# Reworked split-operand layout and loading for the scores, with a rescheduled attention pipeline and an earlier start to the tail

A Trainium2 kernel in raw Bass, reviewed for correctness before it was run.

## The reference

~~~python
import numpy as np
import jax
import jax.numpy as jnp
def _softmax(x, axis=-1):
    return jax.nn.softmax(x, axis=axis)
def _gelu(x):
    return jax.nn.gelu(x, approximate=True)
def _silu(x):
    return jax.nn.silu(x)
def _sigmoid(x):
    return jax.nn.sigmoid(x)
def _layernorm(x, axis=-1, eps=1e-05):
    m = jnp.mean(x, axis=axis, keepdims=True)
    v = jnp.var(x, axis=axis, keepdims=True)
    return (x - m) / jnp.sqrt(v + eps)
def _scatter_add(tgt, idx, src, axis=0):
    return tgt.at[idx].add(src)
def _segment_sum(src, seg, n):
    return jax.ops.segment_sum(src, seg, n)
kernel_name = 'mk_vit_tower_d1_tok_img1024_r4_cdf952'
def setup_inputs(seed: int=0):
    np.random.seed(seed)
    _w = jnp.asarray
    def _rec_inputs():
        import jax
        import jax.numpy as jnp
        _rk = jax.random.key(seed)
        x = jax.random.uniform(jax.random.fold_in(_rk, 1), (16, 3, 256, 256), jnp.float32, 0.0, 1)
        return x
    x = _rec_inputs()
    def _L0_tok_setup():
        import jax, jax.numpy as jnp
        import numpy as np
        _GRAY_W = (0.2989, 0.587, 0.114)
        key = jax.random.key(seed)
        x = jax.random.uniform(key, (32, 3, 256, 256), dtype=jnp.float32)
        sx = jnp.array([[-3.0, 0.0, 3.0], [-10.0, 0.0, 10.0], [-3.0, 0.0, 3.0]], dtype=jnp.float32)
        scharr = jnp.stack([sx, sx.T])[:, None, :, :]
        return {'x': x, 'scharr': scharr}
    _L0_tok_all = _L0_tok_setup()
    _L0_tok_in = {k: v for k, v in _L0_tok_all.items() if k in ('scharr',)}
    del _L0_tok_all
    def _L0_attn_setup():
        import math
        import jax, jax.numpy as jnp
        import numpy as np
        D_MODEL = 256
        N_HEADS = 16
        D_K = D_MODEL // N_HEADS
        D_C = 64
        B, S = (2, 512)
        key = jax.random.key(seed)
        ks = jax.random.split(key, 7)
        sd = lambda fan_in: 1.0 / math.sqrt(fan_in)
        return {'x': jax.random.normal(ks[0], (B, S, D_MODEL), dtype=jnp.float32), 'W_dq': jax.random.uniform(ks[1], (D_MODEL, D_C), minval=-sd(D_MODEL), maxval=sd(D_MODEL), dtype=jnp.float32), 'W_uq': jax.random.uniform(ks[2], (D_C, N_HEADS * D_K), minval=-sd(D_C), maxval=sd(D_C), dtype=jnp.float32), 'W_dkv': jax.random.uniform(ks[3], (D_MODEL, D_C), minval=-sd(D_MODEL), maxval=sd(D_MODEL), dtype=jnp.float32), 'W_uk': jax.random.uniform(ks[4], (D_C, N_HEADS * D_K), minval=-sd(D_C), maxval=sd(D_C), dtype=jnp.float32), 'W_uv': jax.random.uniform(ks[5], (D_C, N_HEADS * D_K), minval=-sd(D_C), maxval=sd(D_C), dtype=jnp.float32), 'W_o': jax.random.uniform(ks[6], (N_HEADS * D_K, D_MODEL), minval=-sd(N_HEADS * D_K), maxval=sd(N_HEADS * D_K), dtype=jnp.float32)}
    _L0_attn_all = _L0_attn_setup()
    _L0_attn_in = {k: v for k, v in _L0_attn_all.items() if k in ('W_dq', 'W_uq', 'W_dkv', 'W_uk', 'W_uv', 'W_o')}
    del _L0_attn_all
    def _L0_ffn_setup():
        import jax, jax.numpy as jnp
        import numpy as np
        key = jax.random.key(seed)
        kx, kw = jax.random.split(key)
        x = jax.random.normal(kx, (32, 1024, 256), dtype=jnp.float32)
        weight = jax.random.normal(kw, (256, 256), dtype=jnp.float32) * 0.01
        return {'x': x, 'weight': weight}
    _L0_ffn_all = _L0_ffn_setup()
    _L0_ffn_in = {k: v for k, v in _L0_ffn_all.items() if k in ('weight',)}
    del _L0_ffn_all
    return {'x': x, 'L0_tok_scharr': _L0_tok_in['scharr'], 'L0_attn_W_dq': _L0_attn_in['W_dq'], 'L0_attn_W_uq': _L0_attn_in['W_uq'], 'L0_attn_W_dkv': _L0_attn_in['W_dkv'], 'L0_attn_W_uk': _L0_attn_in['W_uk'], 'L0_attn_W_uv': _L0_attn_in['W_uv'], 'L0_attn_W_o': _L0_attn_in['W_o'], 'L0_ffn_weight': _L0_ffn_in['weight']}
def reference(x, L0_tok_scharr, L0_attn_W_dq, L0_attn_W_uq, L0_attn_W_dkv, L0_attn_W_uk, L0_attn_W_uv, L0_attn_W_o, L0_ffn_weight):
    import jax
    import jax.numpy as jnp
    def _L0_tok_ref(x, scharr):
        import jax, jax.numpy as jnp
        import numpy as np
        _GRAY_W = (0.2989, 0.587, 0.114)
        w = jnp.asarray(_GRAY_W, dtype=x.dtype)
        gray = jnp.einsum('bchw,c->bhw', x, w)[:, None]
        edges = jax.lax.conv_general_dilated(gray, scharr, window_strides=(1, 1), padding='SAME', dimension_numbers=('NCHW', 'OIHW', 'NCHW'))
        abs_edges = jnp.sqrt(jnp.square(edges))
        edge = abs_edges.sum(axis=1) / 2
        return edge
    def _L0_attn_ref(x, W_dq, W_uq, W_dkv, W_uk, W_uv, W_o):
        import math
        import jax, jax.numpy as jnp
        import numpy as np
        D_MODEL = 256
        N_HEADS = 16
        D_K = D_MODEL // N_HEADS
        D_C = 64
        B, S = (2, 512)
        Bx, Sx, _ = x.shape
        c_q = x @ W_dq
        Q = (c_q @ W_uq).reshape(Bx, Sx, N_HEADS, D_K)
        c_kv = x @ W_dkv
        K = (c_kv @ W_uk).reshape(Bx, Sx, N_HEADS, D_K)
        V = (c_kv @ W_uv).reshape(Bx, Sx, N_HEADS, D_K)
        scores = jnp.einsum('bqhd,bkhd->bhqk', Q, K) / math.sqrt(D_K)
        causal = jnp.tril(jnp.ones((Sx, Sx), dtype=bool))
        scores = jnp.where(causal, scores, -jnp.inf)
        attn = jax.nn.softmax(scores, axis=-1)
        out = jnp.einsum('bhqk,bkhd->bqhd', attn, V).reshape(Bx, Sx, N_HEADS * D_K)
        return out @ W_o
    def _L0_ffn_ref(x, weight):
        import jax, jax.numpy as jnp
        import numpy as np
        b_weight = jnp.sign(weight)
        return jnp.einsum('bsi,oi->bso', x, b_weight)
    h = _L0_tok_ref(x, L0_tok_scharr)
    h = h + _L0_attn_ref(_layernorm(h, axis=-1), L0_attn_W_dq, L0_attn_W_uq, L0_attn_W_dkv, L0_attn_W_uk, L0_attn_W_uv, L0_attn_W_o)
    h = h + _L0_ffn_ref(_layernorm(h, axis=-1), L0_ffn_weight)
    return h
_drawn_inputs = setup_inputs
def setup_inputs(seed=0):
    import zlib
    import numpy as np
    out = dict(_drawn_inputs(seed))
    spreads = {}
    factors = {'L0_attn_W_dq': 8.0, 'L0_attn_W_uq': 8.0, 'L0_attn_W_uk': 8.0}
    for name, (base, spread) in spreads.items():
        noise = np.random.default_rng([zlib.crc32(name.encode()), seed]).standard_normal(out[name].shape)
        drawn = base * np.exp(spread * noise) if base else spread * noise
        out[name] = jnp.asarray(drawn.astype(out[name].dtype))
    for name, factor in factors.items():
        out[name] = (out[name] * factor).astype(out[name].dtype)
    return out
~~~

## The kernel before

This version passed the check below.

Parts that the change does not touch are left out, as marked.

~~~python
import concourse.bass as bass
from concourse import mybir
from contextlib import ExitStack
F32 = mybir.dt.float32
BF16 = mybir.dt.bfloat16
ALU = mybir.AluOpType
ACT = mybir.ActivationFunctionType
AX = mybir.AxisListType
P = 128
IMAGES = 16
CH = 3
S = 256
D = 256
T = S // P
DC = 64
H = 16
DK = D // H
GRAY = (0.2989, 0.587, 0.114)
EPS = 1e-5
TAPS = 3
FILTERS = 2
RB = 32
NB = S // RB
RI = RB + TAPS - 1
KC = TAPS * RI
W2 = D + 2
PARTS = 3
SLOTS = 8
SLOTS_OF_PART = (slice(1, 5, 3), slice(2, 6, 3), slice(0, 8, 7))
COPIES = ((1, 3), (5, 6))
RUN = 3
KQ = 2 * RUN * DK
KM = KQ + PARTS
G = 4
NG = H // G
HALF = H // T
VW = 32
MASK = -3.0e38
SCALE = DK ** -0.5
def held(count):
    return max(count, 0) if isinstance(count, int) else count
class At:
    def __init__(self, j, u, off):
        self.n = 2 * j + (u + off)
        self.slot = (u + off) % 2
        self.turn = j + ((u + off) // 2 + 1)
        self.live = not isinstance(self.n, int) or 0 <= self.n < IMAGES
def steps(engine, step, ahead, behind, first=None, last=None):
    first = -ahead if first is None else first
    last = IMAGES - 1 + behind if last is None else last
    lo = (behind + 3) // 2 * 2
    hi = (IMAGES - ahead) // 2 * 2
    for k in range(first, lo):
        step(k // 2, k % 2)
    if last >= hi:
# ... lines 56 to 60 left out
def build(nc, x, scharr, w_dq, w_uq, w_dkv, w_uk, w_uv, w_o, w_ffn, out):
    gray_dram = nc.dram_tensor("gray_padded", [IMAGES, S + 2, W2], F32, kind="Internal").ap()
    parts_dram = nc.dram_tensor("qk_parts", [IMAGES, SLOTS, T, P, S], BF16, kind="Internal").ap()
    attn_dram = nc.dram_tensor("attn_scratch", [IMAGES, S, D], F32, kind="Internal").ap()
    with ExitStack() as ctx:
        def sb(name, shape, dt=F32):
            return ctx.enter_context(nc.sbuf_tensor(name, shape, dt))
        def sem(name):
            return ctx.enter_context(nc.semaphore(name))
# ... lines 70 to 83 left out
        bank = ctx.enter_context(nc.psum_tensor("bank", [P, 8, 512], F32))
# ... lines 85 to 185 left out
        v_done = sem("v_done")
        v_copied = sem("v_copied")
        part0_done = sem("part0_done")
        rest_done = sem("rest_done")
        part1_done = sem("part1_done")
        part2_done = sem("part2_done")
        copies_done = sem("copies_done")
        st_in = [[sem(f"st_in{s}{h}") for h in range(2)] for s in range(2)]
        v_ready = sem("v_ready")
        row_in = [sem(f"row_in{h}") for h in range(2)]
        hi_done = sem("hi_done")
        lo_done = sem("lo_done")
        max_hi_done = sem("max_hi_done")
        max_lo_done = sem("max_lo_done")
        k0_done = sem("k0_done")
        k1_done = sem("k1_done")
        capped = sem("capped")
        exp0_done = sem("exp0_done")
        exp1_done = sem("exp1_done")
        o_done = sem("o_done")
        o_copied = sem("o_copied")
        cut = [sem(f"cut{i}") for i in range(4)]
        mt_done = sem("mt_done")
        mt_copied = sem("mt_copied")
        ot_done = sem("ot_done")
        recip_done = sem("recip_done")
        attn_done = sem("attn_done")
        attn_out = sem("attn_out")
        a_in = [sem(f"a_in{s}") for s in range(2)]
# ... lines 215 to 231 left out
        def _(sp):
            def load_x(a):
                sp.dma_start(x_sb[:, a.slot, :, :, :],
                             x[bass.ds(a.n, 1)].rearrange("a c (t p) w -> p (a c) t w", p=P)
                             ).then_inc(x_in[a.slot], 16)
            def front(j, u):
                later, ahead, done = At(j, u, 4), At(j, u, 2), At(j, u, -3)
                if done.live:
                    sp.wait_ge(part2_done, done.n + 1)
                    sp.sem_inc(passed[0])
                    sp.wait_ge(copies_done, 2 * (done.n + 1))
                    sp.dma_start(parts_dram[bass.ds(done.n, 1)].rearrange("a c t p s -> p (a c t) s"),
                                 parts[:, done.slot, :, :, :].rearrange("p c t s -> p (c t) s")
                                 ).then_inc(parts_out[done.slot], 16)
                if ahead.live:
                    image = ahead.n * ((S + 2) * W2)
                    starts = [image + dx if isinstance(image, int) else sp.snap(image + dx)
                              for dx in range(TAPS)]
                    sp.wait_ge(gray_done, ahead.n + 1)
                    sp.sem_inc(passed[0])
                    sp.dma_start(gray_dram[bass.ds(ahead.n, 1), 1:S + 1, :]
                                 .rearrange("a (t p) w -> p (a t) w", p=P),
                                 gray[:, ahead.slot, :, :]).then_inc(gray_out[ahead.slot], 16)
                    if later.live:
                        load_x(later)
                    sp.wait_ge(filters_done, held(T * (ahead.n - 1)))
                    sp.sem_inc(passed[0])
                    sp.wait_ge(gray_out[ahead.slot], 16 * ahead.turn)
                    sp.sem_inc(passed[0])
                    if isinstance(ahead.n, int) and ahead.n < 2:
                        sp.wait_ge(edges_out, 32)
                        sp.wait_ge(padded, 3)
                    for dx in range(TAPS):
                        sp.dma_start(rows[dx * RI:(dx + 1) * RI, ahead.slot, :, :],
                                     bass.AP(gray_dram.tensor, starts[dx],
                                             [[W2, RI], [RB * W2, NB], [1, D]])
                                     ).then_inc(rows_in[ahead.slot], 16)
            block_of_slot = T * P * S
            def load_operands(a, hf):
                image = a.n * (SLOTS * block_of_slot)
                for st, run, first, stride in ((q_st, 0, 0, 1), (q_st, 1, 1, 1), (k_st, 0, 4, 0), (k_st, 1, 5, 1)):
                    start = image + (first * block_of_slot + hf * P * S)
                    start = start if isinstance(start, int) else sp.snap(start)
                    sp.dma_start(st[run * RUN * DK:(run + 1) * RUN * DK, a.slot, hf * HALF:(hf + 1) * HALF, :],
                                 bass.AP(parts_dram.tensor, start,
                                         [[stride * block_of_slot, RUN], [HALF * S, DK], [1, HALF * S]])
                                 ).then_inc(st_in[a.slot][hf], 16)
            def rows_of_max(a, hf):
                sp.wait_ge(mt_copied, 2 * a.n + hf + 1)
                sp.sem_inc(passed[0])
                sp.dma_start(q_st[KQ:KM, a.slot, hf * HALF:(hf + 1) * HALF, :],
                             max_rows[:, :]).then_inc(row_in[hf], 16)
            def attention(j, u):
                ahead, here, done, past = At(j, u, 1), At(j, u, 0), At(j, u, -1), At(j, u, -2)
                if done.live:
                    rows_of_max(done, 1)
                if ahead.live and not (isinstance(ahead.n, int) and ahead.n < 1):
                    sp.wait_ge(k1_done, held(NG * (ahead.n - 2) + 2))
                    sp.sem_inc(passed[0])
                    load_operands(ahead, 0)
                if here.live:
                    rows_of_max(here, 0)
                if past.live:
                    sp.wait_ge(attn_done, T * (past.n + 1))
                    sp.dma_start(attn_dram[bass.ds(past.n, 1)].rearrange("a (t p) d -> p (a t) d", p=P),
                                 attn[:, :, :]).then_inc(attn_out, 16)
                if ahead.live and not (isinstance(ahead.n, int) and ahead.n < 1):
                    sp.wait_ge(k1_done, held(NG * (ahead.n - 1)))
                    sp.sem_inc(passed[0])
                    load_operands(ahead, 1)
            def tail(j, u):
                ahead, done = At(j, u, 2), At(j, u, -1)
                if ahead.live:
                    sp.wait_ge(at_done, held(ahead.n - 1))
                    if isinstance(ahead.n, int):
                        sp.wait_ge(attn_out, 16 * IMAGES if ahead.n >= 2 else 16 * (ahead.n + 3))
                    sp.dma_start(a_sb[:, ahead.slot, :, :],
                                 attn_dram[bass.ds(ahead.n, 1)].rearrange("a (t p) d -> p (a t) d", p=P)
                                 ).then_inc(a_in[ahead.slot], 16)
                if done.live:
                    sp.wait_ge(z_done, done.n + 1)
                    sp.dma_start(out[bass.ds(done.n, 1)].rearrange("a (t p) d -> p (a t) d", p=P),
                                 z[:, done.slot, :, :]).then_inc(z_out[done.slot], 16)
            load_x(At(0, 0, 0))
            load_x(At(0, 1, 0))
            sp.wait_ge(padded, 1)
            for dx in range(TAPS):
                sp.dma_start(taps[dx * RI:(dx + 1) * RI, :, :].unsqueeze(3),
                             bass.AP(scharr.tensor, scharr.offset + dx,
                                     [[0, RI], [TAPS * TAPS, FILTERS], [TAPS, TAPS], [1, 1]]),
                             allow_slow_non_contiguous=True).then_inc(taps_in, 16)
# ... lines 323 to 326 left out
            sp.dma_start(raw_k[DC:2 * DC, :], w_uk).then_inc(up_in, 16)
            sp.dma_start(w_c[:, :, 0:DC], w_dq.rearrange("(t p) c -> p t c", p=P)).then_inc(weights_in, 16)
            sp.dma_start(w_c[:, :, DC:2 * DC], w_dkv.rearrange("(t p) c -> p t c", p=P)).then_inc(weights_in, 16)
            sp.dma_start(w_v[DC:2 * DC, :], w_uv).then_inc(weights_in, 16)
            sp.dma_start(raw_w, w_ffn.rearrange("(t p) i -> p t i", p=P)).then_inc(ffn_in, 16)
            sp.dma_start(w_out[:, :, :], w_o.rearrange("(t p) n -> p t n", p=P)).then_inc(weights_in, 16)
            steps(sp, front, 4, 3, first=-2, last=IMAGES)
            sp.wait_ge(parts_out[0], 16)
            load_operands(At(0, 0, 0), 0)
            load_operands(At(0, 0, 0), 1)
            for k in (IMAGES + 1, IMAGES + 2):
                front(k // 2, k % 2)
            for s in range(2):
                sp.wait_ge(parts_out[s], 16 * IMAGES // 2)
            steps(sp, attention, 1, 2, first=0)
            steps(sp, tail, 2, 1)
            sp.wait_ge(attn_out, 16 * IMAGES)
            for s in range(2):
                sp.wait_ge(z_out[s], 16 * IMAGES // 2)
        @block.gpsimd
        def _(pool):
            pool.memset(neg_max[:, :, :], 0.0).then_inc(padded, 1)
# ... lines 349 to 354 left out
            pool.memset(gray[:, :, :, W2 - 1:W2], 0.0).then_inc(bordered, 1)
            pool.memset(ident[:, :], 0.0).then_inc(cleared, 1)
            pool.memset(ident_bf[:, :], 0.0).then_inc(cleared, 1)
            pool.memset(mask_qk[:, :, :], 0.0).then_inc(cleared, 1)
            pool.memset(mask_kq[:, :, :], 0.0).then_inc(cleared, 1)
            pool.memset(cap_kq[:, :], -MASK).then_inc(cleared, 1)
            pool.wait_ge(zeroed, 1)
            for dx in range(TAPS):
                if dx:
                    pool.wait_ge(drawn, dx)
                pool.affine_select(out=diag, in_=diag, compare_op=ALU.not_equal, fill=1.0,
                                   base=-dx * RI, pattern=[[-1, TAPS], [-1, RB]],
                                   channel_multiplier=1).then_inc(drawn, 1)
            pool.wait_ge(cleared, 5)
            for m in (ident, ident_bf):
                pool.affine_select(out=m[:, :], in_=m[:, :], compare_op=ALU.not_equal, fill=1.0, base=0,
# ... lines 371 to 375 left out
            pool.affine_select(out=cap_kq[:, :], in_=cap_kq[:, :], compare_op=ALU.is_ge, fill=MASK,
                               base=0, pattern=[[1, P]], channel_multiplier=-1).then_inc(drawn, 1)
            def front(j, u):
                done = At(j, u, -2)
                if done.live:
                    pool.wait_ge(part1_done, done.n + 1)
                    pool.tensor_tensor(parts[:, done.slot, SLOTS_OF_PART[2], :, :], rest[:, :, :, :],
                                       parts[:, done.slot, SLOTS_OF_PART[1], :, :],
                                       ALU.subtract).then_inc(part2_done, 1)
            def cut_max(a, hf):
                k = 2 * a.n + hf + 1
                heads = slice(hf * HALF, (hf + 1) * HALF)
                pool.wait_ge(max_hi_done, NG * a.n + 2 * hf + 2)
                pool.wait_ge(max_lo_done, NG * a.n + 2 * hf + 2)
                pool.wait_ge(mt_done, held(k - 1))
                pool.sem_inc(passed[1])
# ... lines 392 to 399 left out
                pool.tensor_tensor(max_parts[:, :, 2, :], max_rest[:, :, :], max_parts[:, :, 1, :],
                                   ALU.subtract).then_inc(cut[3], 1)
            def attention(j, u):
                here, done = At(j, u, 0), At(j, u, -1)
                if done.live:
                    cut_max(done, 1)
                if here.live:
                    cut_max(here, 0)
                    pool.wait_ge(o_done, held(NG * (here.n - 1)))
                    pool.sem_inc(passed[1])
                    for t in range(T):
                        last = pool.tensor_copy(v_now[:, here.slot, t, :, 0:DK],
                                                v_all[:, bass.ds(here.n, 1), t, :]
                                                .rearrange("p a (h d) -> p (a h) d", d=DK))
                    last.then_inc(v_ready, 1)
            steps(pool, front, 0, 2)
            pool.wait_ge(band_ready, 1)
            pool.wait_ge(up_ready, 1)
            pool.wait_ge(edges_out, 32)
            pool.memset(v_now[:, :, :, :, DK:VW], 1.0).then_inc(ones_set, 1)
            pool.wait_ge(ones_set, 1)
            pool.memset(k_st[KQ:KM, :, :, :], 1.0).then_inc(ones_set, 1)
            pool.wait_ge(v_copied, IMAGES)
            pool.wait_ge(ones_set, 2)
            steps(pool, attention, 0, 1)
        @block.scalar
        def _(act):
            def front(j, u):
                ahead, here, done, past = At(j, u, 2), At(j, u, 0), At(j, u, -1), At(j, u, -2)
                if here.live:
# ... lines 430 to 436 left out
                if ahead.live:
                    act.wait_ge(x_in[ahead.slot], 16 * ahead.turn)
                    act.wait_ge(gray_out[ahead.slot], held(16 * (ahead.turn - 1)))
                    nc.scalar.activation(gray[:, ahead.slot, :, 1:D + 1], x_sb[:, ahead.slot, 0, :, :],
                                         ACT.Copy, scale=GRAY[0]).then_inc(red_done, 1)
# ... lines 442 to 444 left out
                if past.live:
                    act.wait_ge(qk_done, past.n + 1)
                    act.wait_ge(parts_out[past.slot], held(16 * (past.turn - 1)))
                    nc.scalar.copy(parts[:, past.slot, SLOTS_OF_PART[0], :, :], ps_qk[:, :, :, :]
                                   ).then_inc(part0_done, 1)
                if done.live:
# ... lines 451 to 453 left out
                if past.live:
                    act.wait_ge(v_done, past.n + 1)
                    nc.scalar.copy(v_all[:, bass.ds(past.n, 1), :, :].rearrange("p a t d -> p (a t) d"),
                                   ps_v).then_inc(v_copied, 1)
            def copy_max_rows(a, hf):
                act.wait_ge(mt_done, 2 * a.n + hf + 1)
                if hf:
                    act.wait_ge(row_in[0], 16 * (a.n + 1))
                else:
                    act.wait_ge(row_in[1], held(16 * a.n))
                nc.scalar.copy(max_rows[:, :], ps_mt[0:PARTS * HALF, 0:S]).then_inc(mt_copied, 1)
            def attention(j, u):
                here, done, past = At(j, u, 0), At(j, u, -1), At(j, u, -2)
                for g in range(NG):
                    at = NG * done.n + g
                    if g == 3 and here.live:
                        copy_max_rows(here, 0)
                    if done.live:
                        act.wait_ge(k0_done, at + 1)
                        act.wait_ge(o_done, held(at - NG + 1))
                        nc.scalar.activation(probs[:, g, :, 0:S], ps_k0, ACT.Exp,
                                             scale=SCALE).then_inc(exp0_done, 1)
                    if g == 0 and done.live:
                        copy_max_rows(done, 1)
                    if done.live:
                        act.wait_ge(capped, at + 1)
                        nc.scalar.activation(probs[:, g, :, S:S + P], ps_k1, ACT.Exp,
                                             scale=SCALE).then_inc(exp1_done, 1)
                    late = done if g >= 2 else past
                    if late.live:
                        lg = (g - 2) % NG
                        act.wait_ge(o_done, NG * late.n + lg + 1)
                        if lg == 0:
                            act.wait_ge(ot_done, held(T * (late.n - 1)))
                        nc.scalar.copy(o_un[:, late.slot, lg, :], ps_o).then_inc(o_copied, 1)
            def tail(j, u):
                ahead, here, done = At(j, u, 1), At(j, u, 0), At(j, u, -1)
                if done.live:
# ... lines 492 to 502 left out
            steps(act, front, 2, 2)
            act.wait_ge(gray_done, IMAGES)
            act.wait_ge(filters_done, T * IMAGES)
            steps(act, attention, 0, 2)
            act.wait_ge(sign_ready, 1)
            steps(act, tail, 1, 1)
        @block.vector
        def _(dve):
# ... lines 511 to 542 left out
            def front(j, u):
# ... lines 544 to 569 left out
                if here.live:
# ... lines 571 to 574 left out
                    for t in range(T):
                        nc.vector.tensor_scalar(xn[:, t, :], h_all[:, bass.ds(here.n, 1), t, :]
                                                .rearrange("p a d -> p (a d)"),
                                                mv[:, t, 0:1], rstd[:, t:t + 1],
                                                ALU.subtract, ALU.mult).then_inc(xn_done, 1)
                if past.live:
                    p0, p1 = (parts[:, past.slot, s, :, :] for s in SLOTS_OF_PART[:2])
                    dve.wait_ge(part0_done, past.n + 1)
                    dve.wait_ge(part2_done, held(past.n))
                    nc.vector.tensor_tensor(rest[:, :, :, :], ps_qk[:, :, :, :], p0,
                                            ALU.subtract).then_inc(rest_done, 1)
                    nc.vector.tensor_copy(parts[:, past.slot, COPIES[0][1], :, :],
                                          parts[:, past.slot, COPIES[0][0], :, :]).then_inc(copies_done, 1)
                    dve.wait_ge(rest_done, past.n + 1)
                    nc.vector.tensor_copy(p1, rest[:, :, :, :]).then_inc(part1_done, 1)
                    dve.wait_ge(part1_done, past.n + 1)
                    nc.vector.tensor_copy(parts[:, past.slot, COPIES[1][1], :, :],
                                          parts[:, past.slot, COPIES[1][0], :, :]).then_inc(copies_done, 1)
            def normalize(a, t):
                k = T * a.n + t + 1
                o = ps_m.rearrange("p (h d) -> p h d", d=VW)
                dve.wait_ge(ot_done, k)
                nc.vector.reciprocal(recip[:, t, :], o[:, :, DK]).then_inc(recip_done, 1)
                dve.wait_ge(recip_done, k)
                dve.wait_ge(attn_out, held(16 * a.n))
                nc.vector.tensor_tensor(attn[:, t, :].rearrange("p (h d) -> p h d", d=DK), o[:, :, 0:DK],
                                        recip[:, t, :].unsqueeze(2).to_broadcast([P, H, DK]),
                                        ALU.mult).then_inc(attn_done, 1)
            def attention(j, u):
                here, done, past = At(j, u, 0), At(j, u, -1), At(j, u, -2)
                for g in range(NG):
                    at = NG * here.n + g
                    heads = slice(g * G, (g + 1) * G)
                    if g == 3 and past.live:
                        normalize(past, 1)
                    if here.live:
                        if g % 2 == 0:
                            dve.wait_ge(cut[1], held(2 * here.n - 1 + g // 2))
                        dve.wait_ge(hi_done, at + 1)
                        nc.vector.tensor_reduce(neg_max[:, 1, heads], ps_hi, AX.X, ALU.max,
                                                negate=True).then_inc(max_hi_done, 1)
                    if g == 2 and past.live:
                        normalize(past, 0)
                    if here.live:
                        dve.wait_ge(lo_done, at + 1)
                        nc.vector.tensor_reduce(neg_max[:, 0, heads], ps_lo, AX.X, ALU.max,
                                                negate=True).then_inc(max_lo_done, 1)
                    if done.live:
                        dve.wait_ge(k1_done, NG * done.n + g + 1)
                        nc.vector.tensor_tensor(ps_k1, ps_k1,
                                                cap_kq[:, :].unsqueeze(1).to_broadcast([P, G, P]),
                                                ALU.min).then_inc(capped, 1)
            def tail(j, u):
                here, done = At(j, u, 0), At(j, u, -1)
                if here.live:
                    dve.wait_ge(proj_done, here.n + 1)
                    dve.wait_ge(z_done, held(here.n - 1))
                    nc.vector.tensor_tensor(y[:, here.slot, :, :], ps_y[here.slot],
                                            h_all[:, bass.ds(here.n, 1), :, :]
                                            .rearrange("p a t d -> p (a t) d"), ALU.add).then_inc(y_done, 1)
                    dve.wait_ge(y_done, here.n + 1)
                    dve.sem_inc(passed[2])
                    for t in range(T):
                        nc.vector.bn_stats(stats[:, t, :], y[:, here.slot, t, :]).then_inc(stats2_done, 1)
                    for t in range(T):
                        dve.wait_ge(stats2_done, T * here.n + t + 1)
                        dve.sem_inc(passed[2])
                        nc.vector.bn_aggr(mv[:, t, :], stats[:, t, :]).then_inc(mv2_done, 1)
                    dve.wait_ge(mv2_done, T * (here.n + 1))
# ... lines 644 to 652 left out
                if done.live:
                    dve.wait_ge(ffn_done, done.n + 1)
                    dve.wait_ge(z_out[done.slot], held(16 * (done.turn - 1)))
                    nc.vector.tensor_tensor(z[:, done.slot, :, :], ps_z[done.slot],
                                            y[:, done.slot, :, :], ALU.add).then_inc(z_done, 1)
# ... lines 658 to 668 left out
        def _(pe):
            def turn(dst, src, done):
                for c in range(T):
                    for t in range(T):
# ... lines 673 to 675 left out
            def filters(here, t):
# ... lines 677 to 681 left out
                last.then_inc(filters_done, 1)
            def front(j, u):
                here, done, past = At(j, u, 0), At(j, u, -1), At(j, u, -2)
                if here.live:
                    pe.wait_ge(rows_in[here.slot], 3 * 16 * here.turn)
                    for t in range(T):
                        pe.wait_ge(abs_done, held(T * (here.n - 1) + t + 1))
# ... lines 689 to 693 left out
                if past.live:
                    pe.wait_ge(c_copied, past.n + 1)
                    pe.wait_ge(rest_done, held(past.n))
                    for i, w in enumerate((w_q, w_k)):
                        for t in range(T):
                            last = nc.tensor.matmul(ps_qk[:, i, t, :],
                                                    w[:, t, :, :].rearrange("p d h -> p (d h)"),
                                                    c_t[:, past.slot, :], start=True, stop=True)
                    last.then_inc(qk_done, 1)
                if done.live:
                    pe.wait_ge(xt_copied, done.n + 1)
                    for c in range(T):
                        last = nc.tensor.matmul(ps_c, w_c[:, c, :], xn_t[:, c, :],
                                                start=(c == 0), stop=(c == T - 1))
                    last.then_inc(c_done, 1)
                if past.live:
                    pe.wait_ge(v_copied, held(past.n))
                    for t in range(T):
                        last = nc.tensor.matmul(ps_v[:, t, :], c_t[:, past.slot, t * P:(t + 1) * P], w_v[:, :],
                                                start=True, stop=True)
                    last.then_inc(v_done, 1)
            two = G // 2
            def hi_scores(a, g):
                at = NG * a.n + g
                q = q_st[0:KQ, a.slot, :, :]
                k = k_st[0:KQ, a.slot, :, :]
                if g % 2 == 0:
                    pe.wait_ge(st_in[a.slot][g // 2], 4 * 16 * a.turn)
                pe.wait_ge(max_hi_done, held(at))
                for b in range(2):
                    for i in range(two):
                        hh = g * G + b * two + i
                        nc.tensor.matmul(ps_hi[:, b * two + i, :], q[:, hh, P:S], k[:, hh, :],
                                         start=(i == 0), stop=False, skip_group_check=True)
                    last = nc.tensor.matmul(ps_hi[:, b * two:(b + 1) * two, P:S], ident_bf[:, :],
                                            mask_qk[:, 0:two, :], start=False, stop=True,
                                            skip_group_check=True)
                last.then_inc(hi_done, 1)
            def lo_scores(a, g):
                q = q_st[0:KQ, a.slot, :, :]
                k = k_st[0:KQ, a.slot, :, :]
                pe.wait_ge(max_lo_done, held(NG * a.n + g))
                for i in range(G):
                    hh = g * G + i
                    nc.tensor.matmul(ps_lo[:, i, :], q[:, hh, 0:P], k[:, hh, 0:P],
                                     start=(i == 0), stop=False, skip_group_check=True)
                nc.tensor.matmul(ps_lo[:, :, :], ident_bf[:, :], mask_qk[:, :, :], start=False, stop=True,
                                 skip_group_check=True).then_inc(lo_done, 1)
            def key_scores(a, g):
                at = NG * a.n + g
                q = q_st[0:KM, a.slot, :, :]
                k = k_st[0:KM, a.slot, :, :]
# ... lines 746 to 758 left out
                for i in range(G):
                    hh = g * G + i
                    last = nc.tensor.matmul(ps_k1[:, i, :], k[:, hh, P:S], q[:, hh, P:S],
                                            start=True, stop=True)
                last.then_inc(k1_done, 1)
            def values(a, g):
                at = NG * a.n + g
                if g == 0:
                    pe.wait_ge(v_ready, a.n + 1)
                pe.wait_ge(exp1_done, at + 1)
                pe.wait_ge(o_copied, held(at))
                for i in range(G):
                    nc.tensor.matmul(ps_o[i * VW:(i + 1) * VW, :], v_now[:, a.slot, 0, g * G + i, :],
                                     probs[:, g, i, 0:S], start=True, stop=False, skip_group_check=True)
                for i in range(G):
                    last = nc.tensor.matmul(ps_o[i * VW:(i + 1) * VW, P:S], v_now[:, a.slot, 1, g * G + i, :],
                                            probs[:, g, i, S:S + P], start=False, stop=True,
                                            skip_group_check=True)
                last.then_inc(o_done, 1)
            def turn_max(a, hf):
                pe.wait_ge(cut[3], 2 * a.n + hf + 1)
                pe.wait_ge(mt_copied, held(2 * a.n + hf))
                for t in range(T):
                    last = nc.tensor.transpose(ps_mt[0:PARTS * HALF, t * P:(t + 1) * P],
                                               max_parts[:, t, :, :].rearrange("p c h -> p (c h)"),
                                               ident_bf[:, :])
                last.then_inc(mt_done, 1)
            def turn_output(a, t):
                for g in range(NG):
                    last = nc.tensor.transpose(ps_m[:, g * P:(g + 1) * P],
                                               o_un[:, a.slot, g, t * P:(t + 1) * P], ident[:, :])
                last.then_inc(ot_done, 1)
            def attention(j, u):
                here, done, past = At(j, u, 0), At(j, u, -1), At(j, u, -2)
                for g in range(NG):
                    if here.live:
                        hi_scores(here, g)
                        if g == 3:
                            pe.wait_ge(attn_done, held(T * (here.n - 1)))
                            turn_max(here, 0)
                        lo_scores(here, g)
                    if g == 2 and past.live:
                        if done.live:
                            pe.wait_ge(mt_copied, 2 * (done.n + 1))
                        pe.wait_ge(attn_done, held(T * past.n))
                        pe.wait_ge(o_copied, NG * (past.n + 1))
                        turn_output(past, 0)
                    if done.live:
                        key_scores(done, g)
                    if g == 0 and done.live:
                        turn_max(done, 1)
                    late = done if g >= 2 else past
                    if late.live:
                        values(late, (g - 2) % NG)
                    if g == 2 and past.live:
                        pe.wait_ge(attn_done, T * past.n + 1)
                        turn_output(past, 1)
            def product(dst, src_t, w, done):
                for t in range(T):
                    for c in range(T):
                        last = nc.tensor.matmul(dst[:, t, :], src_t[:, c, t * P:(t + 1) * P], w[:, c, :],
                                                start=(c == 0), stop=(c == T - 1))
                last.then_inc(done, 1)
            def tail(j, u):
# ... lines 823 to 827 left out
                if done.live:
                    pe.wait_ge(yn_done, T * (done.n + 1))
                    pe.wait_ge(yt_copied, held(done.n - 1))
                    turn(ps_yt[done.slot], yn, yt_done)
                if ahead.live:
                    pe.wait_ge(a_in[ahead.slot], 16 * ahead.turn)
                    pe.wait_ge(at_copied, held(ahead.n - 1))
                    turn(ps_at[ahead.slot], a_sb[:, ahead.slot, :, :], at_done)
                if done.live:
                    pe.wait_ge(yt_copied, done.n + 1)
                    pe.wait_ge(z_done, held(done.n - 1))
                    product(ps_z[done.slot], yn_t, w_sign, ffn_done)
            pe.wait_ge(drawn, TAPS + 5)
            pe.wait_ge(band_ready, 1)
            pe.wait_ge(compared, 2)
            turn(ps_w, signs, turned)
            pe.wait_ge(up_ready, 1)
            pe.wait_ge(weights_in, 4 * 16)
            steps(pe, front, 0, 2)
            pe.wait_ge(xt_copied, IMAGES)
            pe.wait_ge(abs_done, T * IMAGES)
            pe.wait_ge(c_copied, IMAGES)
            pe.wait_ge(ones_set, 2)
            pe.wait_ge(rest_done, IMAGES)
            pe.wait_ge(v_copied, IMAGES)
            pe.wait_ge(sign_ready, 1)
            steps(pe, attention, 0, 2)
            pe.wait_ge(max_lo_done, NG * IMAGES)
            pe.wait_ge(exp1_done, NG * IMAGES)
            pe.wait_ge(o_copied, NG * IMAGES)
            pe.wait_ge(attn_done, T * IMAGES)
            steps(pe, tail, 1, 1)
_INS = ['x', 'L0_tok_scharr', 'L0_attn_W_dq', 'L0_attn_W_uq', 'L0_attn_W_dkv', 'L0_attn_W_uk',
        'L0_attn_W_uv', 'L0_attn_W_o', 'L0_ffn_weight']
def kernel(**inputs):
    import numpy as _np
    import concourse.bacc as _bacc
# ... lines 865 to 868 left out
    for name in _INS:
        a = _np.ascontiguousarray(inputs[name])
        arrays[f"in_{name}"] = a
        args.append(nc.dram_tensor(f"in_{name}", a.shape, _mybir.dt.from_np(a.dtype), kind="ExternalInput").ap())
    out = nc.dram_tensor("out_dram", (IMAGES, S, D), F32, kind="ExternalOutput").ap()
# ... lines 874 to 877 left out
~~~

## The change

The change stores each bf16 part of Q and K once, six slots instead of eight, and forms the six hi/lo products with three paired strided loads per operand, so the Vector engine no longer makes duplicate copies. It loads image 0's operands sooner and sets the constant rows of `k_st` at start-up. Inside attention it moves the max transposes, the output transposes and the normalisations to slots where their inputs are already ready. The tail's first two loads and transposes may overlap the last image's normalisation.

~~~diff
--- before.py
+++ after.py
@@ -24,13 +24,14 @@
 RI = RB + TAPS - 1
 KC = TAPS * RI
 W2 = D + 2
 PARTS = 3
-SLOTS = 8
-SLOTS_OF_PART = (slice(1, 5, 3), slice(2, 6, 3), slice(0, 8, 7))
-COPIES = ((1, 3), (5, 6))
-RUN = 3
-KQ = 2 * RUN * DK
+SLOTS = 2 * PARTS
+SLOTS_OF_PART = (slice(0, 5, 4), slice(1, 6, 4), slice(2, 4))
+PRODUCTS = 6
+FROM_Q = ((0, 0), (1, 0), (0, 2))
+FROM_K = ((4, 1), (4, 1), (3, 1))
+KQ = PRODUCTS * DK
 KM = KQ + PARTS
 G = 4
 NG = H // G
 HALF = H // T
@@ -188,9 +189,8 @@
         part0_done = sem("part0_done")
         rest_done = sem("rest_done")
         part1_done = sem("part1_done")
         part2_done = sem("part2_done")
-        copies_done = sem("copies_done")
         st_in = [[sem(f"st_in{s}{h}") for h in range(2)] for s in range(2)]
         v_ready = sem("v_ready")
         row_in = [sem(f"row_in{h}") for h in range(2)]
         hi_done = sem("hi_done")
@@ -238,9 +238,8 @@
                 later, ahead, done = At(j, u, 4), At(j, u, 2), At(j, u, -3)
                 if done.live:
                     sp.wait_ge(part2_done, done.n + 1)
                     sp.sem_inc(passed[0])
-                    sp.wait_ge(copies_done, 2 * (done.n + 1))
                     sp.dma_start(parts_dram[bass.ds(done.n, 1)].rearrange("a c t p s -> p (a c t) s"),
                                  parts[:, done.slot, :, :, :].rearrange("p c t s -> p (c t) s")
                                  ).then_inc(parts_out[done.slot], 16)
                 if ahead.live:
@@ -268,15 +267,16 @@
                                      ).then_inc(rows_in[ahead.slot], 16)
             block_of_slot = T * P * S
             def load_operands(a, hf):
                 image = a.n * (SLOTS * block_of_slot)
-                for st, run, first, stride in ((q_st, 0, 0, 1), (q_st, 1, 1, 1), (k_st, 0, 4, 0), (k_st, 1, 5, 1)):
-                    start = image + (first * block_of_slot + hf * P * S)
-                    start = start if isinstance(start, int) else sp.snap(start)
-                    sp.dma_start(st[run * RUN * DK:(run + 1) * RUN * DK, a.slot, hf * HALF:(hf + 1) * HALF, :],
-                                 bass.AP(parts_dram.tensor, start,
-                                         [[stride * block_of_slot, RUN], [HALF * S, DK], [1, HALF * S]])
-                                 ).then_inc(st_in[a.slot][hf], 16)
+                for st, pairs in ((q_st, FROM_Q), (k_st, FROM_K)):
+                    for i, (first, stride) in enumerate(pairs):
+                        start = image + (first * block_of_slot + hf * P * S)
+                        start = start if isinstance(start, int) else sp.snap(start)
+                        sp.dma_start(st[i * 2 * DK:(i + 1) * 2 * DK, a.slot, hf * HALF:(hf + 1) * HALF, :],
+                                     bass.AP(parts_dram.tensor, start,
+                                             [[stride * block_of_slot, 2], [HALF * S, DK], [1, HALF * S]])
+                                     ).then_inc(st_in[a.slot][hf], 16)
             def rows_of_max(a, hf):
                 sp.wait_ge(mt_copied, 2 * a.n + hf + 1)
                 sp.sem_inc(passed[0])
                 sp.dma_start(q_st[KQ:KM, a.slot, hf * HALF:(hf + 1) * HALF, :],
@@ -290,16 +290,16 @@
                     sp.sem_inc(passed[0])
                     load_operands(ahead, 0)
                 if here.live:
                     rows_of_max(here, 0)
+                if ahead.live and not (isinstance(ahead.n, int) and ahead.n < 1):
+                    sp.wait_ge(k1_done, held(NG * (ahead.n - 1)))
+                    sp.sem_inc(passed[0])
+                    load_operands(ahead, 1)
                 if past.live:
                     sp.wait_ge(attn_done, T * (past.n + 1))
                     sp.dma_start(attn_dram[bass.ds(past.n, 1)].rearrange("a (t p) d -> p (a t) d", p=P),
                                  attn[:, :, :]).then_inc(attn_out, 16)
-                if ahead.live and not (isinstance(ahead.n, int) and ahead.n < 1):
-                    sp.wait_ge(k1_done, held(NG * (ahead.n - 1)))
-                    sp.sem_inc(passed[0])
-                    load_operands(ahead, 1)
             def tail(j, u):
                 ahead, done = At(j, u, 2), At(j, u, -1)
                 if ahead.live:
                     sp.wait_ge(at_done, held(ahead.n - 1))
@@ -311,8 +311,9 @@
                 if done.live:
                     sp.wait_ge(z_done, done.n + 1)
                     sp.dma_start(out[bass.ds(done.n, 1)].rearrange("a (t p) d -> p (a t) d", p=P),
                                  z[:, done.slot, :, :]).then_inc(z_out[done.slot], 16)
+            LAST_X = IMAGES - 4
             load_x(At(0, 0, 0))
             load_x(At(0, 1, 0))
             sp.wait_ge(padded, 1)
             for dx in range(TAPS):
@@ -329,18 +330,21 @@
             sp.dma_start(w_c[:, :, DC:2 * DC], w_dkv.rearrange("(t p) c -> p t c", p=P)).then_inc(weights_in, 16)
             sp.dma_start(w_v[DC:2 * DC, :], w_uv).then_inc(weights_in, 16)
             sp.dma_start(raw_w, w_ffn.rearrange("(t p) i -> p t i", p=P)).then_inc(ffn_in, 16)
             sp.dma_start(w_out[:, :, :], w_o.rearrange("(t p) n -> p t n", p=P)).then_inc(weights_in, 16)
-            steps(sp, front, 4, 3, first=-2, last=IMAGES)
+            steps(sp, front, 4, 3, first=-2, last=LAST_X)
             sp.wait_ge(parts_out[0], 16)
             load_operands(At(0, 0, 0), 0)
             load_operands(At(0, 0, 0), 1)
-            for k in (IMAGES + 1, IMAGES + 2):
+            for k in range(LAST_X + 1, IMAGES + 3):
                 front(k // 2, k % 2)
             for s in range(2):
                 sp.wait_ge(parts_out[s], 16 * IMAGES // 2)
-            steps(sp, attention, 1, 2, first=0)
-            steps(sp, tail, 2, 1)
+            steps(sp, attention, 1, 2, first=0, last=IMAGES)
+            for k in (-2, -1):
+                tail(k // 2, k % 2)
+            attention((IMAGES + 1) // 2, (IMAGES + 1) % 2)
+            steps(sp, tail, 2, 1, first=0)
             sp.wait_ge(attn_out, 16 * IMAGES)
             for s in range(2):
                 sp.wait_ge(z_out[s], 16 * IMAGES // 2)
         @block.gpsimd
@@ -357,8 +361,11 @@
             pool.memset(ident_bf[:, :], 0.0).then_inc(cleared, 1)
             pool.memset(mask_qk[:, :, :], 0.0).then_inc(cleared, 1)
             pool.memset(mask_kq[:, :, :], 0.0).then_inc(cleared, 1)
             pool.memset(cap_kq[:, :], -MASK).then_inc(cleared, 1)
+            pool.wait_ge(cleared, 5)
+            pool.memset(k_st[KQ:KM, :, :, :], 1.0).then_inc(ones_set, 1)
+            pool.wait_ge(ones_set, 1)
             pool.wait_ge(zeroed, 1)
             for dx in range(TAPS):
                 if dx:
                     pool.wait_ge(drawn, dx)
@@ -416,10 +423,8 @@
             pool.wait_ge(band_ready, 1)
             pool.wait_ge(up_ready, 1)
             pool.wait_ge(edges_out, 32)
             pool.memset(v_now[:, :, :, :, DK:VW], 1.0).then_inc(ones_set, 1)
-            pool.wait_ge(ones_set, 1)
-            pool.memset(k_st[KQ:KM, :, :, :], 1.0).then_inc(ones_set, 1)
             pool.wait_ge(v_copied, IMAGES)
             pool.wait_ge(ones_set, 2)
             steps(pool, attention, 0, 1)
         @block.scalar
@@ -465,17 +470,17 @@
             def attention(j, u):
                 here, done, past = At(j, u, 0), At(j, u, -1), At(j, u, -2)
                 for g in range(NG):
                     at = NG * done.n + g
-                    if g == 3 and here.live:
-                        copy_max_rows(here, 0)
                     if done.live:
                         act.wait_ge(k0_done, at + 1)
                         act.wait_ge(o_done, held(at - NG + 1))
                         nc.scalar.activation(probs[:, g, :, 0:S], ps_k0, ACT.Exp,
                                              scale=SCALE).then_inc(exp0_done, 1)
                     if g == 0 and done.live:
                         copy_max_rows(done, 1)
+                    if g == 2 and here.live:
+                        copy_max_rows(here, 0)
                     if done.live:
                         act.wait_ge(capped, at + 1)
                         nc.scalar.activation(probs[:, g, :, S:S + P], ps_k1, ACT.Exp,
                                              scale=SCALE).then_inc(exp1_done, 1)
@@ -582,15 +587,10 @@
                     dve.wait_ge(part0_done, past.n + 1)
                     dve.wait_ge(part2_done, held(past.n))
                     nc.vector.tensor_tensor(rest[:, :, :, :], ps_qk[:, :, :, :], p0,
                                             ALU.subtract).then_inc(rest_done, 1)
-                    nc.vector.tensor_copy(parts[:, past.slot, COPIES[0][1], :, :],
-                                          parts[:, past.slot, COPIES[0][0], :, :]).then_inc(copies_done, 1)
                     dve.wait_ge(rest_done, past.n + 1)
                     nc.vector.tensor_copy(p1, rest[:, :, :, :]).then_inc(part1_done, 1)
-                    dve.wait_ge(part1_done, past.n + 1)
-                    nc.vector.tensor_copy(parts[:, past.slot, COPIES[1][1], :, :],
-                                          parts[:, past.slot, COPIES[1][0], :, :]).then_inc(copies_done, 1)
             def normalize(a, t):
                 k = T * a.n + t + 1
                 o = ps_m.rearrange("p (h d) -> p h d", d=VW)
                 dve.wait_ge(ot_done, k)
@@ -605,17 +605,15 @@
                 for g in range(NG):
                     at = NG * here.n + g
                     heads = slice(g * G, (g + 1) * G)
                     if g == 3 and past.live:
-                        normalize(past, 1)
+                        normalize(past, 0)
                     if here.live:
                         if g % 2 == 0:
                             dve.wait_ge(cut[1], held(2 * here.n - 1 + g // 2))
                         dve.wait_ge(hi_done, at + 1)
                         nc.vector.tensor_reduce(neg_max[:, 1, heads], ps_hi, AX.X, ALU.max,
                                                 negate=True).then_inc(max_hi_done, 1)
-                    if g == 2 and past.live:
-                        normalize(past, 0)
                     if here.live:
                         dve.wait_ge(lo_done, at + 1)
                         nc.vector.tensor_reduce(neg_max[:, 0, heads], ps_lo, AX.X, ALU.max,
                                                 negate=True).then_inc(max_lo_done, 1)
@@ -623,8 +621,10 @@
                         dve.wait_ge(k1_done, NG * done.n + g + 1)
                         nc.vector.tensor_tensor(ps_k1, ps_k1,
                                                 cap_kq[:, :].unsqueeze(1).to_broadcast([P, G, P]),
                                                 ALU.min).then_inc(capped, 1)
+                    if g == 3 and past.live:
+                        normalize(past, 1)
             def tail(j, u):
                 here, done = At(j, u, 0), At(j, u, -1)
                 if here.live:
                     dve.wait_ge(proj_done, here.n + 1)
@@ -717,9 +717,9 @@
                 at = NG * a.n + g
                 q = q_st[0:KQ, a.slot, :, :]
                 k = k_st[0:KQ, a.slot, :, :]
                 if g % 2 == 0:
-                    pe.wait_ge(st_in[a.slot][g // 2], 4 * 16 * a.turn)
+                    pe.wait_ge(st_in[a.slot][g // 2], PRODUCTS * 16 * a.turn)
                 pe.wait_ge(max_hi_done, held(at))
                 for b in range(2):
                     for i in range(two):
                         hh = g * G + b * two + i
@@ -792,28 +792,27 @@
                 here, done, past = At(j, u, 0), At(j, u, -1), At(j, u, -2)
                 for g in range(NG):
                     if here.live:
                         hi_scores(here, g)
-                        if g == 3:
-                            pe.wait_ge(attn_done, held(T * (here.n - 1)))
-                            turn_max(here, 0)
                         lo_scores(here, g)
-                    if g == 2 and past.live:
-                        if done.live:
-                            pe.wait_ge(mt_copied, 2 * (done.n + 1))
-                        pe.wait_ge(attn_done, held(T * past.n))
-                        pe.wait_ge(o_copied, NG * (past.n + 1))
-                        turn_output(past, 0)
                     if done.live:
                         key_scores(done, g)
                     if g == 0 and done.live:
+                        pe.wait_ge(attn_done, held(T * (done.n - 1)))
                         turn_max(done, 1)
+                    if g == 2 and here.live:
+                        turn_max(here, 0)
+                    if g == 3 and past.live:
+                        pe.wait_ge(attn_done, T * past.n + 1)
+                        turn_output(past, 1)
                     late = done if g >= 2 else past
                     if late.live:
                         values(late, (g - 2) % NG)
                     if g == 2 and past.live:
-                        pe.wait_ge(attn_done, T * past.n + 1)
-                        turn_output(past, 1)
+                        pe.wait_ge(mt_copied, 2 * (past.n + 2) + 1 if here.live else 2 * IMAGES)
+                        pe.wait_ge(attn_done, held(T * past.n))
+                        pe.wait_ge(o_copied, NG * (past.n + 1))
+                        turn_output(past, 0)
             def product(dst, src_t, w, done):
                 for t in range(T):
                     for c in range(T):
                         last = nc.tensor.matmul(dst[:, t, :], src_t[:, c, t * P:(t + 1) * P], w[:, c, :],
@@ -835,8 +834,10 @@
                     turn(ps_at[ahead.slot], a_sb[:, ahead.slot, :, :], at_done)
                 if done.live:
                     pe.wait_ge(yt_copied, done.n + 1)
                     pe.wait_ge(z_done, held(done.n - 1))
+                    if isinstance(done.n, int) and done.n == 0:
+                        pe.wait_ge(attn_done, T * IMAGES)
                     product(ps_z[done.slot], yn_t, w_sign, ffn_done)
             pe.wait_ge(drawn, TAPS + 5)
             pe.wait_ge(band_ready, 1)
             pe.wait_ge(compared, 2)
@@ -846,17 +847,16 @@
             steps(pe, front, 0, 2)
             pe.wait_ge(xt_copied, IMAGES)
             pe.wait_ge(abs_done, T * IMAGES)
             pe.wait_ge(c_copied, IMAGES)
-            pe.wait_ge(ones_set, 2)
+            pe.wait_ge(ones_set, 1)
             pe.wait_ge(rest_done, IMAGES)
             pe.wait_ge(v_copied, IMAGES)
             pe.wait_ge(sign_ready, 1)
             steps(pe, attention, 0, 2)
             pe.wait_ge(max_lo_done, NG * IMAGES)
             pe.wait_ge(exp1_done, NG * IMAGES)
             pe.wait_ge(o_copied, NG * IMAGES)
-            pe.wait_ge(attn_done, T * IMAGES)
             steps(pe, tail, 1, 1)
 _INS = ['x', 'L0_tok_scharr', 'L0_attn_W_dq', 'L0_attn_W_uq', 'L0_attn_W_dkv', 'L0_attn_W_uk',
         'L0_attn_W_uv', 'L0_attn_W_o', 'L0_ffn_weight']
 def kernel(**inputs):
~~~

## The check

The check is the build for the chip, then a run in the instruction-level simulator with its race detector on. The run must end, and the outputs must be finite and agree with the reference within bounds. The ways it can end:

A. it passes
B. a data race: two accesses to the same memory (SBUF, PSUM or DRAM) that nothing orders, a PSUM bank conflict among them
C. a semaphore race: a wait that different increments can meet, or an increment or clear that is not ordered with a wait and can change what the wait sees
D. deadlock or hang: instructions wait on each other for ever, whether the build finds the cycle, the simulator stops, or the run times out
E. NaN or inf turns up in an output or on the way
F. wrong values: finite, but they differ from the reference by more than the check allows
G. a read of memory that was never written or still holds another tile's data, or an access out of bounds
H. the build refuses the kernel: no space, an operand or instruction that the hardware rules do not allow, or a check of the builder such as low-precision accumulation
I. the chip stops the program with an error

## The review, before the run

**Operand layout.** `SLOTS_OF_PART` gives slots 0,4 to part 0, slots 1,5 to part 1 and slots 2,3 to part 2. The order is therefore q0,q1,q2,k2,k0,k1.
- `FROM_Q` reads (q0,q0),(q1,q1),(q0,q2). `FROM_K` reads (k0,k1),(k0,k1),(k2,k0).
- The products are q0k0, q0k1, q1k0, q1k1, q0k2 and q2k0, the same six as before.
- Each load fills 32 partitions. `KQ` stays 96, and all six slots are written before they are read.

**`st_in` counts.** Three Q and three K DMAs give 6·16 = 96 per half. The wait is `PRODUCTS * 16 * a.turn`. Each wait covers every DMA of its half, so partial increments cannot satisfy it.

**`parts` without copies.** SP waits only on `part2_done`. Pool reaches that through `part1_done`, and DVE reaches `part1_done` through `part0_done` and `rest_done`, so all three writers are covered. ACT's `parts_out` wait still guards reuse of the slot.

**Bank shared by `ps_mt` and `ps_m`.** The waits show that they share a bank; the Trainium skill's PSUM page says overlapping accesses by two engines there are an error. PE order at step n:
- `turn_max(n-1,1)` follows `attn_done` ≥ 2(n-2), so `normalize(n-3,1)` has finished.
- `turn_max(n,0)` at g=2 follows `mt_copied` ≥ 2n.
- `turn_output(n-2,0)` follows `mt_copied` ≥ 2(past+2)+1 = 2n+1, the copy of (n,0).
- `turn_output(n-2,1)` follows `attn_done` ≥ 2(n-2)+1.
- At n=16 and 17 the `mt_copied` wait becomes 32, and ACT's copy of `turn_max(15,1)` at step 16 supplies the last increment.

**Deadlock.** Step n was traced on all engines.
- ACT's `copy_max_rows(n,0)` needs `turn_max(n,0)`, earlier in PE order, and `row_in[1]` ≥ 16n, SP's first item of the step.
- DVE's `normalize(n-2,0)` at g=3 needs PE's end of g=2. PE's g=3 wait needs only that normalisation.
- DVE's last `normalize` comes after `capped`, so ACT is not starved.
- `attn_out` ≥ 16(n-2) comes from SP step n-1. The operand load now ahead of that store waits only for `key_scores(n-2,3)`.
- Step 17 drains with `attn_done` 31, then 32. No cycle was found.

**Operand reuse.** Half 0 of image n+1 waits `k1_done` ≥ 4(n-1)+2 and half 1 waits 4n. Both cover the last reader in that slot.

**SP trip counts.** Front runs -2..12, then 13..18, so parts go out for images 0..15. Attention runs 0..16, then 17. Tail runs -2, -1, then 0..16. Nothing is skipped or repeated. Image 0's operands wait `parts_out[0]` ≥ 16. Image 2's store cannot add to that early, because ACT waits for image 0's store first.

**`ones_set`.** The first increment is now `k_st`, and Pool waits on it long before the `v_now` memset. PE needs only 1: `v_now` reaches it through Pool's wait for 2 and then `v_ready`.

**Early tail.** `tail(-2)` and `tail(-1)` read `attn_dram[0]` and `[1]`, while the store still to come writes `[15]`. The normaliser's `attn_out` wait keeps the stores sequential, so 48 and 64 prove that images 0 and 1 landed. Image 2 onward waits for 256.

**Least trusted.** Two places rest on allocations not shown.
- PE's `attn_done` wait moved to the first `ps_z` product. That is right if `ps_m` lies in a `ps_z` bank. If it lay under `ps_at` or `ps_y`, PE could write while DVE reads. Attention's tiles total eight banks with `ps_m` natural as the last, and `ps_z` is the tail's last pair, which fits.
- `k_st` is set, and `q_st`/`k_st` loaded, earlier than before. ACT's `gray_done` and `filters_done` waits before attention suggest that its outputs reuse front buffers. The `band_ready`, `up_ready` and `edges_out` waits stay ahead of the `v_now` memset, which suggests that `v_now`, not `k_st`, covers the set-up scratch. SP has no such guard for the operand tiles, consistent with separate storage.

**Build and numerics.** SP needs 24 snapped addresses per trip instead of 16, each short-lived. The zero-stride DRAM source was already in use. The arithmetic is unchanged.

Chances: A 73%, B 13%, C 3%, D 4%, E 1%, F 2%, G 1%, H 2%, I 1%.
Forecast: A

## The result

The version passed the check.

## An earlier try

An earlier version of this change failed with a data race:

~~~text
PsumBankConflict: PSUM bank conflict (core 0): PE WRITE(bank) and the earlier DVE READ(bank) both use PSUM bank 7, partitions 0-31, and nothing orders them: the earlier instruction is DVE instruction #491 and engine PE is only synchronized with DVE instructions through #489. Two engines may not access one 2048-byte PSUM bank within the same 32-partition quadrant at the same time, reads included and whether or not their bytes overlap (here partitions 0-127 on DVE and 0-127 on PE): the bank is one single-ported RAM per partition and the hardware does not arbitrate. On trn2 the NEFF runs to completion and NRT reports TRAINIUM_NC_ERROR_TYPE_PSUM_COLLISION (NRT_EXEC_COMPLETED_WITH_ERR, code 1004), a colliding read can return corrupted data and a colliding Activation or DVE write is mostly dropped; measured for every pairing of a PE write, an Activation read or write and a DVE read or write in one block, clean across quadrants and across banks. Order the two with a semaphore wait, or put them on different banks. (neuron-cc's scheduler fences such pairs, in a pass concourse does not run; Tile serializes the accesses to each PSUM bank.)
[cut]
~~~

From that version to this one:

~~~diff
--- before.py
+++ after.py
@@ -803,18 +803,19 @@
                         turn_max(here, 0)
                     if g == 3 and past.live:
                         pe.wait_ge(attn_done, T * past.n + 1)
                         turn_output(past, 1)
                     late = done if g >= 2 else past
                     if late.live:
                         values(late, (g - 2) % NG)
                     if g == 2 and past.live:
                         pe.wait_ge(mt_copied, 2 * (past.n + 2) + 1 if here.live else 2 * IMAGES)
+                        pe.wait_ge(attn_done, held(T * past.n))
                         pe.wait_ge(o_copied, NG * (past.n + 1))
                         turn_output(past, 0)
             def product(dst, src_t, w, done):
                 for t in range(T):
                     for c in range(T):
                         last = nc.tensor.matmul(dst[:, t, :], src_t[:, c, t * P:(t + 1) * P], w[:, c, :],
                                                 start=(c == 0), stop=(c == T - 1))
                 last.then_inc(done, 1)
             def tail(j, u):
~~~

## Which parts matter

Each of these was run through the same check:

- the change without its part at lines 337 to 421 (from `for k in (IMAGES + 1, IMAGES + 2):`) of the kernel before: deadlocked ("DeadlockException: Deadlock detected! / simulate(): machine quiescent with 8 timeline(s) still parked — deadlock: /   core 0 I-1176: parked on SemWait { wait: SyncWait { sync_type: semaphore, id: 126, ant_name: Some("parts_out0"), wait_mode: sem_ge_imm, wait_value: Some(96), wait_reg: None }, receive_overhead_ns: 8 }")
- the change without its part at lines 809 to 858 (from `turn_max(done, 1)`) of the kernel before: deadlocked ("DeadlockException: Deadlock detected! / simulate(): machine quiescent with 9 timeline(s) still parked — deadlock: /   core 0 I-1241: parked on SemWait { wait: SyncWait { sync_type: semaphore, id: 174, ant_name: Some("mt_done"), wait_mode: sem_ge_imm, wait_value: Some(1), wait_reg: None }, receive_overhead_ns: 4 }")

## Why

**Bank 7 at the end of attention.** This is the riskiest place, and the earlier try decides it. That version lacked `pe.wait_ge(attn_done, held(T * past.n))` before `turn_output(past, 0)` and raced on bank 7.

For most steps the line repeats a wait already passed. At g=0 PE waits `attn_done` ≥ `T * (done.n - 1)`. With `done.n` = n-1 and `past.n` = n-2, both thresholds are 2(n-2).

Step 17 differs. `done` is image 16, so `done.live` is false and the g=0 wait is not emitted. `past` is image 15, and `normalize(14, 1)` is the last item of DVE's step 16. The other two waits of the earlier try do not reach it:
- `mt_copied` ≥ 32 is met by ACT's copy in step 16.
- `o_copied` ≥ 64 leads through `exp1_done` and `capped` to DVE's last `ALU.min`, which stands just before `normalize(14, 1)` in DVE order.

So PE could write `ps_m` while `normalize(14, 1)` still read it. The restored line asks for 30 there, and that normalisation supplies the 30th increment.

The tool text gives partitions 0-127 for PE. `turn_max` writes only `PARTS*HALF` = 24, and the one added line, which holds back `turn_output`, cured the race, so the write is `turn_output`, and `ps_m` lies in bank 7.

**`ps_mt` against `ps_m`.** `turn_output(n-2, 0)` waits `mt_copied` ≥ `2 * (past.n + 2) + 1` = 2n+1, the copy of (n,0). A threshold one lower would admit the write before that copy had read the rows (not run).

**The moved max transpose.** One run kept the removal of `turn_max(here, 0)` from g=3 but not its new place at g=2. PE's step 0 then has no producer for `mt_done`.
- ACT's `copy_max_rows(0, 0)` in step 0 waits for 1.
- In step 1, Pool's `cut_max(0, 1)` also waits for 1.
- PE's next producer, `turn_max(0, 1)` in step 1, waits `cut[3]` ≥ 2, which only that Pool step supplies.

The run parked on `mt_done` at 1.

**SP's front steps.** One run kept `last=LAST_X` = 12 but not `range(LAST_X + 1, IMAGES + 3)`. SP went from step 12 to step 17.
- Step 13 would have stored image 10, so `parts_out[0]` had five stores, 80.
- ACT's step 14 waits for 16·(7-1) = 96 before it copies image 12.
- SP's step 17 waits `part2_done` ≥ 15, which needs image 12.

The run parked on `parts_out0` at 96. With the new range, steps 13 to 18 store images 10 to 15.

**Operands.** Six loads per half give 96, and PE waits `PRODUCTS * 16 * a.turn`. Left at 4·16, the wait could be met with loads still in flight (not run). Slots q0,q1,q2,k2,k0,k1 with `FROM_Q` and `FROM_K` give the same six products as before. A mismatched pair would have changed values (not run).

**Constant rows.** The `k_st` memset now gives the first `ones_set` increment, and Pool waits on it before going on. PE's wait for 1 therefore means those rows.

**Early tail.** Loads of images 0 and 1 wait `attn_out` ≥ 48 and 64. The stores are sequential, because each normalisation waits for the previous store. The `ps_z` product waits `attn_done` ≥ 32.

**Not settled.** The two runs deadlock before they test attention's waits on bank 7 or the tail. The part left out of the second run (lines 809 to 858) also held the `ps_z` wait and the removal of the older wait before the tail, but that run stopped long before the tail, so the need of the `ps_z` wait is open. The allocations of `ps_z`, `ps_at`, `a_sb` and `k_st` are left out; only the pass says that nothing there raced.

## On a chip

Nothing shown ran on a chip, so timing there is open. By the Trainium skill's DMA page the engine count follows the slowest dimensions of both sides, here 2 in DRAM and 32 partitions, so each operand load would use two engines; the semaphores make that a matter of speed, not of order.

## The review in hindsight

The forecast was right. It rested on the trace of the bank shared by `ps_mt` and `ps_m`, and the count of trips on SP. The guess that `ps_m` is the last bank agrees with the "bank 7" of the earlier try.

There is one real flaw. For the first output transpose the review quotes only "`turn_output(n-2,0)` follows `mt_copied` ≥ 2(past+2)+1 = 2n+1, the copy of (n,0)". It leaves out `pe.wait_ge(attn_done, held(T * past.n))`, the line whose absence made the earlier try race. At n=17 it checked the `mt_copied` value, but not that the g=0 `attn_done` wait drops out with `done.live`. The trace would have read the same with the fault present.

The deadlock part names the right group for the operand load ahead of the store: that store is in SP step n-1, where `ahead.n` is n, so half 1 waits `k1_done` ≥ 4(n-1), which is `key_scores(n-2,3)`.

## What to carry to other kernels

In a software pipeline, a wait that looks redundant may be covered only by another wait under a guard such as `done.live`. Recount the last drain steps, where that guard is false, before dropping either one. The Trainium skill's PSUM page counts accesses of two engines to one bank and quadrant at the same time as a collision, reads against reads included and even at different addresses, so tiles that share a bank need the order in both directions. When work moves between steps or a loop range is shortened, check that the removal and the new place both exist: in both runs here the removal without the new place deadlocked.
